# Rescheduling the attention-phase pipeline: query projection one unit earlier, and a new order of Vector-engine score, low-part and side-chain work within each unit

A Trainium2 kernel in raw Bass, reviewed for correctness before it was run.

## The reference

~~~python
import numpy as np
import jax
import jax.numpy as jnp
def _softmax(x, axis=-1):
    return jax.nn.softmax(x, axis=axis)
def _gelu(x):
    return jax.nn.gelu(x, approximate=True)
def _silu(x):
    return jax.nn.silu(x)
def _sigmoid(x):
    return jax.nn.sigmoid(x)
def _layernorm(x, axis=-1, eps=1e-05):
    m = jnp.mean(x, axis=axis, keepdims=True)
    v = jnp.var(x, axis=axis, keepdims=True)
    return (x - m) / jnp.sqrt(v + eps)
def _scatter_add(tgt, idx, src, axis=0):
    return tgt.at[idx].add(src)
def _segment_sum(src, seg, n):
    return jax.ops.segment_sum(src, seg, n)
kernel_name = 'mk_xattn_ffn_d1_seqx_r4_a8d2b6'
def setup_inputs(seed: int=0):
    np.random.seed(seed)
    _w = jnp.asarray
    def _rec_inputs():
        import jax
        import jax.numpy as jnp
        _rk = jax.random.key(seed)
        x = -0.0002928 + 1 * jax.random.normal(jax.random.fold_in(_rk, 1), (16, 256, 256), jnp.float32)
        _lenS = 256 - jax.random.randint(jax.random.fold_in(_rk, 7), (16,), 0, max(1, 256 // 4) + 1, jnp.int32)
        _lenS2 = 77 - jax.random.randint(jax.random.fold_in(_rk, 8), (16,), 0, max(1, 77 // 4) + 1, jnp.int32)
        _ctx_1024P = jax.random.normal(jax.random.fold_in(_rk, 11), (16, 16, 256), jnp.float32)
        _ctx_1024c = jax.random.dirichlet(jax.random.fold_in(_rk, 511), 0.3 * jnp.ones((16,), jnp.float32), (16, 77))
        _ctx_1024t = jnp.einsum('bsk,bkd->bsd', _ctx_1024c, _ctx_1024P)
        _ctx_1024t = _ctx_1024t * jax.lax.rsqrt(jnp.mean(jnp.square(_ctx_1024t)) + 1e-12) * 0.953939
        ctx_1024 = -1.39393e-06 + 0.999914 * (_ctx_1024t + 0.3 * jax.random.normal(jax.random.fold_in(_rk, 611), (16, 77, 256), jnp.float32))
        return (x, ctx_1024)
    x, ctx_1024 = _rec_inputs()
    def _L0_xattn_setup():
        import jax, jax.numpy as jnp
        import numpy as np
        D_MODEL = 256
        H = 16
        D_K = D_MODEL // H
        key = jax.random.key(seed)
        ks = jax.random.split(key, 11)
        B, S = (2, 512)
        scale = 1.0 / np.sqrt(D_MODEL)
        inp = {'q': jax.random.normal(ks[0], (B, S, D_MODEL), jnp.float32), 'k': jax.random.normal(ks[1], (B, S, D_MODEL), jnp.float32), 'v': jax.random.normal(ks[2], (B, S, D_MODEL), jnp.float32), 'w_q': jax.random.normal(ks[3], (D_MODEL, D_MODEL), jnp.float32) * scale, 'b_q': jnp.zeros((D_MODEL,), jnp.float32), 'w_k': jax.random.normal(ks[4], (D_MODEL, D_MODEL), jnp.float32) * scale, 'b_k': jnp.zeros((D_MODEL,), jnp.float32), 'w_v': jax.random.normal(ks[5], (D_MODEL, D_MODEL), jnp.float32) * scale, 'b_v': jnp.zeros((D_MODEL,), jnp.float32), 'w_o': jax.random.normal(ks[6], (D_MODEL, D_MODEL), jnp.float32) * scale, 'b_o': jnp.zeros((D_MODEL,), jnp.float32)}
        return inp
    _L0_xattn_all = _L0_xattn_setup()
    _L0_xattn_in = {k: v for k, v in _L0_xattn_all.items() if k in ('w_q', 'b_q', 'w_k', 'b_k', 'w_v', 'b_v', 'w_o', 'b_o')}
    del _L0_xattn_all
    def _L0_ffn_setup():
        import jax, jax.numpy as jnp
        import numpy as np
        NUM_EXPERTS = 8
        TOP_K = 2
        key = jax.random.key(seed)
        k1, k2, k3, k4, k5 = jax.random.split(key, 5)
        B, S, D, F = (4, 512, 256, 1024)
        return {'hidden_states': jax.random.normal(k1, (B, S, D), dtype=jnp.float32), 'router_w': jax.random.normal(k2, (D, NUM_EXPERTS), dtype=jnp.float32) * 0.02, 'gate_w': jax.random.normal(k3, (NUM_EXPERTS, D, F), dtype=jnp.float32) * 0.02, 'up_w': jax.random.normal(k4, (NUM_EXPERTS, D, F), dtype=jnp.float32) * 0.02, 'down_w': jax.random.normal(k5, (NUM_EXPERTS, F, D), dtype=jnp.float32) * 0.02}
    _L0_ffn_all = _L0_ffn_setup()
    _L0_ffn_in = {k: v for k, v in _L0_ffn_all.items() if k in ('router_w', 'gate_w', 'up_w', 'down_w')}
    del _L0_ffn_all
    return {'x': x, 'ctx_1024': ctx_1024, 'L0_xattn_w_q': _L0_xattn_in['w_q'], 'L0_xattn_b_q': _L0_xattn_in['b_q'], 'L0_xattn_w_k': _L0_xattn_in['w_k'], 'L0_xattn_b_k': _L0_xattn_in['b_k'], 'L0_xattn_w_v': _L0_xattn_in['w_v'], 'L0_xattn_b_v': _L0_xattn_in['b_v'], 'L0_xattn_w_o': _L0_xattn_in['w_o'], 'L0_xattn_b_o': _L0_xattn_in['b_o'], 'L0_ffn_router_w': _L0_ffn_in['router_w'], 'L0_ffn_gate_w': _L0_ffn_in['gate_w'], 'L0_ffn_up_w': _L0_ffn_in['up_w'], 'L0_ffn_down_w': _L0_ffn_in['down_w']}
def reference(x, ctx_1024, L0_xattn_w_q, L0_xattn_b_q, L0_xattn_w_k, L0_xattn_b_k, L0_xattn_w_v, L0_xattn_b_v, L0_xattn_w_o, L0_xattn_b_o, L0_ffn_router_w, L0_ffn_gate_w, L0_ffn_up_w, L0_ffn_down_w):
    import jax
    import jax.numpy as jnp
    def _L0_xattn_ref(q, k, v, w_q, b_q, w_k, b_k, w_v, b_v, w_o, b_o):
        import jax, jax.numpy as jnp
        import numpy as np
        D_MODEL = 256
        H = 16
        D_K = D_MODEL // H
        B, S, _ = q.shape
        def proj(x, w, b):
            y = jnp.einsum('bsd,ed->bse', x, w) + b
            return y.reshape(B, -1, H, D_K).transpose(0, 2, 1, 3)
        qh = proj(q, w_q, b_q)
        kh = proj(k, w_k, b_k)
        vh = proj(v, w_v, b_v)
        scores = jnp.einsum('bhqd,bhkd->bhqk', qh, kh) / jnp.sqrt(jnp.float32(D_K))
        attn = jax.nn.softmax(scores, axis=-1)
        ctx = jnp.einsum('bhqk,bhkd->bhqd', attn, vh)
        ctx = ctx.transpose(0, 2, 1, 3).reshape(B, -1, D_MODEL)
        return jnp.einsum('bsd,ed->bse', ctx, w_o) + b_o
    def _L0_ffn_ref(hidden_states, router_w, gate_w, up_w, down_w):
        import jax, jax.numpy as jnp
        import numpy as np
        NUM_EXPERTS = 8
        TOP_K = 2
        B, S, D = hidden_states.shape
        x = hidden_states.reshape(-1, D)
        T = x.shape[0]
        logits = x @ router_w
        probs = jax.nn.softmax(logits.astype(jnp.float32), axis=-1)
        top_w, top_i = jax.lax.top_k(probs, TOP_K)
        top_w = top_w.astype(x.dtype)
        cw = jnp.zeros((T, NUM_EXPERTS), dtype=x.dtype)
        cw = cw.at[jnp.arange(T)[:, None], top_i].set(top_w)
        out = jnp.zeros_like(x)
        for e in range(NUM_EXPERTS):
            h = jax.nn.silu(x @ gate_w[e]) * (x @ up_w[e])
            out = out + cw[:, e:e + 1] * (h @ down_w[e])
        return out.reshape(B, S, D)
    x = x + _L0_xattn_ref(_layernorm(x, axis=-1), ctx_1024, ctx_1024, L0_xattn_w_q, L0_xattn_b_q, L0_xattn_w_k, L0_xattn_b_k, L0_xattn_w_v, L0_xattn_b_v, L0_xattn_w_o, L0_xattn_b_o)
    x = x + _L0_ffn_ref(_layernorm(x, axis=-1), L0_ffn_router_w, L0_ffn_gate_w, L0_ffn_up_w, L0_ffn_down_w)
    return x
_drawn_inputs = setup_inputs
def setup_inputs(seed=0):
    import zlib
    import numpy as np
    out = dict(_drawn_inputs(seed))
    spreads = {'L0_xattn_b_q': (0.0, 0.391),
     'L0_xattn_b_k': (0.0, 0.8),
     'L0_xattn_b_v': (0.0, 0.1),
     'L0_xattn_b_o': (0.0, 0.1)}
    factors = {'L0_ffn_router_w': 8.0,
     'L0_ffn_gate_w': 7.765,
     'L0_ffn_up_w': 7.673,
     'L0_ffn_down_w': 7.684}
    for name, (base, spread) in spreads.items():
        noise = np.random.default_rng([zlib.crc32(name.encode()), seed]).standard_normal(out[name].shape)
        drawn = base * np.exp(spread * noise) if base else spread * noise
        out[name] = jnp.asarray(drawn.astype(out[name].dtype))
    for name, factor in factors.items():
        out[name] = (out[name] * factor).astype(out[name].dtype)
    return out
~~~

## The kernel before

This version passed the check below.

Parts that the change does not touch are left out, as marked.

~~~python
from contextlib import ExitStack
import numpy as np
import concourse.bass as bass
from concourse import mybir
from concourse.alu_op_type import AluOpType as ALU
F32 = mybir.dt.float32
F16 = mybir.dt.float16
I32 = mybir.dt.int32
U32 = mybir.dt.uint32
ACT = mybir.ActivationFunctionType
AX = mybir.AxisListType
P = 128
B, S, D = 16, 256, 256
KS = 77
H, DK = 16, 16
E, F = 8, 1024
T = B * S
KC = D // P
NT = S // P
FC = F // P
HG = 4
UNITS = NT * H // HG
VW = DK + 1
EPS = 1e-5
WS = 32.0
S_SCALE = 1.0 / (WS * WS * 4.0)
H_DOWN = 1.0 / 256.0
TS = 256
PAD = 2 * TS
REGION = T + PAD
RW = D + E + 1
WCOLS = 3 * KC * F
PIECE = 512
PIECES = WCOLS // PIECE
STEPS = FC // 2
RSQRT_SEED = 0x5F3759DF
LN_STEPS = 1 + 3 + 9 + 1
LOW_ON_ACT = (1, 2, 3, 4, 5, 6)
ROUTE = 3
STAGES = 6
SCATTER = 2 * NT * 16
LOW = -3.0e38
class At:
    def __init__(self, plus, reg=None, times=0):
        self.plus, self.reg, self.times = plus, reg, times
    def __add__(self, n):
        return At(self.plus + n, self.reg, self.times)
    def __sub__(self, n):
        return self + (-n)
    def value(self, per, k=0):
        n = per * self.plus + k
        return n if self.reg is None else self.reg * (per * self.times) + n
def after(eng, sem, value):
    if not isinstance(value, int) or value > 0:
        eng.wait_ge(sem, value)
def apart(eng, passed):
    eng.sem_inc(passed, 1)
def build(nc, x, ctx_t, w_q, b_q, w_k, b_k, w_v, b_v, w_o, b_o, router_w, gate_w, up_w, down_w, out):
    rows_dram = nc.dram_tensor("expert_rows", (E * REGION, RW), F32, kind="Internal").ap()
    x_tiles = x.rearrange("(b t p) d -> b p t d", t=NT, p=P)
    out_tiles = out[0:T, :].rearrange("(b t p) d -> b p t d", t=NT, p=P)
    with ExitStack() as stack:
        def sb(name, shape, dt=F32):
            return stack.enter_context(nc.sbuf_tensor(name, shape, dt))
        def bank(name):
            return stack.enter_context(nc.psum_tensor(name, [P, 512], F32))
        def sem(name):
            return stack.enter_context(nc.semaphore(name))
# ... lines 69 to 91 left out
        bo = sb("bo", [P, D])
        xin = sb("xin", [P, NT, D])
        xn = sb("xn", [P, NT, D])
        ln_stats = sb("ln_stats", [P, 2 * NT, 6])
# ... lines 96 to 111 left out
        v_parts = sb("v_parts", [KS, 2, 2, H, VW], F16)
        row_max = sb("row_max", [P, 2, HG])
        probs = sb("probs", [P, 2, HG, KS])
        pt_hi = sb("pt_hi", [KS, 2, HG * P], F16)
        pt_lo = sb("pt_lo", [KS, 2, HG * P], F16)
        inv_sum = sb("inv_sum", [P, H])
        att = sb("att", [P, NT, D])
        at_hi = sb("at_hi", [P, KC, S], F16)
        at_lo = sb("at_lo", [P, KC, S], F16)
        xres = sb("xres", [P, NT, D])
        x2 = sb("x2", [P, NT, D])
        x2n = sb("x2n", [P, NT, D])
        x2t = sb("x2t", [P, KC, 2, S], F16)
# ... lines 125 to 162 left out
        banks = [bank(f"bank{n}") for n in range(8)]
        ps_score = [banks[0], banks[1]]
        ps_probs = [banks[2], banks[3]]
        ps_att, ps_a, ps_r, ps_c = banks[4:8]
# ... lines 167 to 182 left out
        const_ready = sem("const_ready")
        x_in = sem("x_in")
        xres_in = sem("xres_in")
        cx_in = sem("cx_in")
# ... lines 187 to 201 left out
        s_made = sem("s_made")
        max_ready = sem("max_ready")
        shifted = sem("shifted")
        exp_ready = sem("exp_ready")
# ... lines 206 to 217 left out
        xb_ready = sem("xb_ready")
        x2_ready = sem("x2_ready")
        x_summed = sem("x_summed")
        x2_summed = sem("x2_summed")
        ln = sem("ln")
        x2n_ready = sem("x2n_ready")
# ... lines 224 to 268 left out
        def batches(eng, body):
            for first in range(STAGES):
                body(*[At(first - stage) if first >= stage else None for stage in range(STAGES)])
            with eng.Fori(0, (B - STAGES) // 2) as k:
                for odd in range(2):
                    body(*[At(STAGES + odd - stage, k, 2) for stage in range(STAGES)])
            for first in range(B, B + STAGES - 1):
                body(*[At(first - stage) if first - stage < B else None for stage in range(STAGES)])
        def unit(c, b, a, u):
            at, v = (c, u + UNITS) if u < 0 else (b, u) if u < UNITS else (a, u - UNITS)
            return (at, v) if at else None
        def low_done(eng, i, u):
            back, v = divmod(u, UNITS)
            on_act = v in LOW_ON_ACT
            done = [w for w in range(v + 1) if (w in LOW_ON_ACT) == on_act]
            per = len(LOW_ON_ACT) if on_act else UNITS - len(LOW_ON_ACT)
            after(eng, lo_by_act if on_act else lo_by_dve, i.value(per, per * back + len(done)))
        def of_act(u):
            return len([w for w in LOW_ON_ACT if w <= u])
        def experts(eng, body):
            with eng.Fori(0, E // 2) as pair:
# ... lines 290 to 295 left out
        def _(sp):
            for n, w in enumerate((w_q, w_k, w_v, w_o)):
                sp.dma_start(w_stage[:, n, :, :], w.rearrange("(c p) e -> p c e", p=P)).then_inc(w_in, 16)
            sp.dma_start(xin[:], x_tiles[0]).then_inc(x_in, 16)
            sp.dma_start(cx[:], ctx_t[0].rearrange("(c p) k -> p c k", p=P)).then_inc(cx_in, 16)
            sp.dma_start(bq[:], b_q).then_inc(r_in, 16)
# ... lines 302 to 307 left out
            def load_a(j):
                after(sp, xn_ready, j.value(NT))
                sp.dma_start(xin[:], x_tiles[bass.ds(j.value(1), 1)].rearrange("a p t d -> p (a t) d")).then_inc(x_in, 16)
                after(sp, cx_lo_ready, j.value(1))
                sp.dma_start(cx[:], ctx_t[bass.ds(j.value(1), 1)].rearrange("a (c p) k -> p (a c) k", p=P)).then_inc(cx_in, 16)
            def store_c(j):
                after(sp, x2_ready, j.value(1, 1))
                sp.dma_start(out_tiles[bass.ds(j.value(1), 1)].rearrange("a p t d -> p (a t) d"), x2[:]).then_inc(x2_out, 16)
            def load_c(j):
                after(sp, x2_ready, j.value(1))
                sp.dma_start(xres[:], x_tiles[bass.ds(j.value(1), 1)].rearrange("a p t d -> p (a t) d")).then_inc(xres_in, 16)
            load_a(At(1))
# ... lines 320 to 356 left out
        def _(pe):
            def three(dst, a_hi, a_lo, b_hi, b_lo, chunks):
                for c in range(chunks):
                    pe.matmul(dst, a_hi(c), b_hi(c), start=c == 0, stop=False)
                    pe.matmul(dst, a_hi(c), b_lo(c), start=False, stop=False)
                    mm = pe.matmul(dst, a_lo(c), b_hi(c), start=False, stop=c == chunks - 1)
                return mm
            def turn_x(j):
                after(pe, xn_ready, j.value(NT, NT))
# ... lines 366 to 370 left out
            def project_kv(j):
# ... lines 372 to 377 left out
                three(ps_a[0:KS, KC * KS:KC * KS + D], lambda c: cx_hi[:, c, :], lambda c: cx_lo[:, c, :],
                      lambda c: w_hi[:, 2, c, :], lambda c: w_lo[:, 2, c, :], KC).then_inc(kv_made, 1)
            def project_q(j):
                after(pe, xt_lo_ready, j.value(1, 1))
                for m in range(KC):
# ... lines 383 to 386 left out
            def score(i, par, u):
# ... lines 388 to 393 left out
                after(pe, shifted, i.value(UNITS, u - 1))
                keys = [k_diag[:, par, l, m, half * HG:(half + 1) * HG, :].rearrange("p h k -> p (h k)") for l in range(2)]
                three(ps_score[u % 2][:, 0:HG * KS],
                      lambda c: q_hi[:, par, m, t * P:(t + 1) * P], lambda c: q_lo[:, par, m, t * P:(t + 1) * P],
                      lambda c: keys[0], lambda c: keys[1], 1).then_inc(s_made, 1)
            def turn_probs(i, u):
                after(pe, exp_ready, i.value(UNITS, u + 1))
                low_done(pe, i, u - 2)
                for h in range(HG):
                    mm = pe.matmul(ps_probs[u % 2][0:KS, h * P:(h + 1) * P], probs[:, u % 2, h, :], ident[:], is_transpose=True,
                                   start=h == 0, stop=h == HG - 1)
                mm.then_inc(p_turned, 1)
            def take_high(i, u):
# ... lines 407 to 409 left out
            def weigh_values(i, par, u):
# ... lines 411 to 415 left out
                low_done(pe, i, u)
                for g in range(HG):
                    h = v * HG + g
                    mm = three(ps_att[:, h * VW:(h + 1) * VW],
                               lambda c: pt_hi[:, u % 2, g * P:(g + 1) * P], lambda c: pt_lo[:, u % 2, g * P:(g + 1) * P],
                               lambda c: v_parts[:, par, 0, h, :], lambda c: v_parts[:, par, 1, h, :], 1)
                mm.then_inc(pv_made, 1)
            def turn_att(j):
                after(pe, att_ready, j.value(NT, NT))
                after(pe, x2_ready, j.value(1))
                for t in range(NT):
                    for c in range(KC):
                        mm = pe.transpose(ps_c[:, c * S + t * P:c * S + (t + 1) * P], att[:, t, c * P:(c + 1) * P], ident[:])
                mm.then_inc(at_turned, 1)
            def project_o(j):
                after(pe, at_lo_ready, j.value(1, 1))
                for t in range(NT):
                    mm = three(ps_c[:, t * D:(t + 1) * D],
                               lambda c: at_hi[:, c, t * P:(t + 1) * P], lambda c: at_lo[:, c, t * P:(t + 1) * P],
                               lambda c: w_hi[:, 3, c, :], lambda c: w_lo[:, 3, c, :], KC)
                mm.then_inc(o_made, 1)
            def turn_x2(r, par):
                after(pe, row_ready, r.value(2, 2))
                after(pe, slots_ready, r.value(1))
                parts = rows[:, par, :, 0:D].bitcast(F16)
                for c in range(KC):
                    for l in range(2):
                        for t in range(NT):
                            mm = pe.transpose(ps_x2t[:, c, l, t * P:(t + 1) * P],
                                              parts[:, t, l * D + c * P:l * D + (c + 1) * P], ident16[:])
                mm.then_inc(x2_turned, 1)
            def router(r):
                after(pe, x2t_ready, r.value(1, 1))
                for t in range(NT):
                    mm = three(ps_logits[:, t, :],
                               lambda c: x2t[:, c, 0, t * P:(t + 1) * P], lambda c: x2t[:, c, 1, t * P:(t + 1) * P],
                               lambda c: r_hi[:, c, :], lambda c: r_lo[:, c, :], KC)
                mm.then_inc(logits_made, 1)
            def ranks(r):
                after(pe, both_ready, r.value(1, 1))
                pe.matmul(ps_ranks[0], before[:], both16[:, 0, :], start=True, stop=True)
                pe.matmul(ps_ranks[1], before[:], both16[:, 1, :], start=True, stop=False)
                pe.matmul(ps_ranks[1], ones16[:], both16[:, 0, :], start=False, stop=True)
                pe.matmul(ps_ranks[2], ones16[:], both16[:, 0, :], start=True, stop=False)
                pe.matmul(ps_ranks[2], ones16[:], both16[:, 1, :], start=False, stop=True).then_inc(ranks_made, 1)
            pe.wait_ge(const_ready, 10)
            pe.wait_ge(w_lo_ready, 5)
            def body(n, a, b, c, r, z):
                extra = {0: [(z, ranks)],
                         1: [(a, turn_x), (c, turn_att)],
                         3: [(a, project_q), (c, project_o)],
                         4: [(r, lambda r: turn_x2(r, r.plus % 2))],
                         5: [(r, router)],
                         7: [(n, project_kv)]}
                for u in range(UNITS):
                    if at := unit(c, b, a, u + 2):
                        score(at[0], at[0].plus % 2, at[1])
                    if (at := unit(c, b, a, u - 1)) and at[1] in LOW_ON_ACT:
                        take_high(*at)
                    if at := unit(c, b, a, u - 2):
                        weigh_values(at[0], at[0].plus % 2, at[1])
                    if b:
                        turn_probs(b, u)
                    for at, stage in extra.get(u, []):
                        if at:
                            stage(at)
            batches(pe, body)
            def turn_rows(g):
                pe.wait_ge(raw_in, g * 16 + 16)
                parts = raw[:, :, 0:D].bitcast(F16)
                for c in range(KC):
                    for s in range(2):
                        for l in range(2):
                            mm = pe.transpose(ps_xt[c][:, l, s * P:(s + 1) * P],
                                              parts[:, s, l * D + c * P:l * D + (c + 1) * P], ident16[:])
                mm.then_inc(xg_turned, 1)
            def gate_up(g, parity, s):
                if s == 0:
                    pe.wait_ge(xg_act, g + 1)
                    pe.wait_ge(xg_vec, g + 1)
                if s >= 2:
                    pe.wait_ge(h_ready, g * STEPS + (s - 1))
                for k in range(2):
                    f = 2 * s + k
                    for m, dst in ((0, ps_gate[s % 2]), (1, ps_up[s % 2])):
                        at = lambda c: m * KC * F + c * F + f * P
                        mm = three(dst[:, k * TS:(k + 1) * TS],
                                   lambda c: e_hi[:, parity, at(c):at(c) + P], lambda c: e_lo[:, parity, at(c):at(c) + P],
# ... lines 504 to 542 left out
        def _(act):
# ... lines 544 to 549 left out
            def split_x(j):
                after(act, xt_turned, j.value(1, 1))
                after(act, q_made, j.value(1))
                act.activation(xt_hi[:].rearrange("p c s -> p (c s)"), ps_a[:], ACT.Copy).then_inc(xt_hi_ready, 1)
            def split_q(j, par):
                after(act, q_made, j.value(1, 1))
                after(act, s_made, j.value(UNITS, -UNITS))
                for m in range(KC):
                    act.activation(q_hi[:, par, m, :], ps_a[:, m * S:(m + 1) * S], ACT.Identity,
                                   bias=bq32[:, m:m + 1]).then_inc(q_hi_ready, 1)
            def exponentials(i, u):
                after(act, shifted, i.value(UNITS, u + 1))
                act.activation(probs[:, u % 2, :, :], probs[:, u % 2, :, :], ACT.Exp, scale=S_SCALE).then_inc(exp_ready, 1)
            def split_probs(i, u):
                after(act, p_turned, i.value(UNITS, u + 1))
                after(act, pv_made, i.value(UNITS, u - 1))
                act.activation(pt_hi[:, u % 2, :], ps_probs[u % 2][0:KS, :], ACT.Copy).then_inc(pt_hi_ready, 1)
            def split_att(j):
                after(act, at_turned, j.value(1, 1))
                after(act, o_made, j.value(1))
                act.activation(at_hi[:].rearrange("p c s -> p (c s)"), ps_c[:], ACT.Copy).then_inc(at_hi_ready, 1)
            def copy_x2(r):
                after(act, x2_turned, r.value(1, 1))
                act.activation(x2t[:].rearrange("p c l s -> p (c l s)"), ps_x2t[:].rearrange("p c l s -> p (c l s)"),
                               ACT.Copy).then_inc(x2t_ready, 1)
            def router_exp(r):
                after(act, shift_ready, r.value(1, 1))
                act.activation(expl[:], expl[:], ACT.Exp, scale=1.0 / WS).then_inc(expl_ready, 1)
            def low_probs(i, u):
                after(act, p_rest, i.value(len(LOW_ON_ACT), of_act(u)))
                act.activation(pt_lo[:, u % 2, :], ps_probs[u % 2][0:KS, :], ACT.Copy).then_inc(lo_by_act, 1)
            def norm(j, which, src, dst, used, per, ready, m):
                after(act, ln, m.value(LN_STEPS, LN_STEPS))
                after(act, used, j.value(per))
                for t in range(NT):
                    at = which * NT + t
                    act.activation(dst[:, t, :], src[:, t, :], ACT.Identity, bias=ln_bias[:, at:at + 1],
                                   scale=ln_rstd[:, at:at + 1]).then_inc(ready, 1)
            def body(n, a, b, c, r, z):
                m = a or (r and r + 3)
                extra = {0: [(a, lambda j: norm(j, 0, xin, xn, xt_turned, 1, xn_ready, m))],
                         1: [(a, split_x), (c, split_att)],
                         2: [(r, lambda j: norm(j, 1, x2, x2n, row_ready, 2, x2n_ready, m))],
                         4: [(a, lambda j: split_q(j, j.plus % 2)), (r, copy_x2)],
                         7: [(r, router_exp)]}
                for u in range(UNITS):
                    if b:
                        split_probs(b, u)
                    if (at := unit(c, b, a, u - 1)) and at[1] in LOW_ON_ACT:
                        low_probs(*at)
                    if at := unit(c, b, a, u + 1):
                        exponentials(*at)
                    for at, stage in extra.get(u, []):
                        if at:
                            stage(at)
            batches(act, body)
            def split_weights(e, parity, n):
                cols = slice(n * PIECE, (n + 1) * PIECE)
                act.activation(e_hi[:, parity, cols], e_stage[:, cols], ACT.Copy, scale=WS).then_inc(e_hi_ready, 1)
            act.wait_ge(e_in, 48)
            for n in range(PIECES):
                split_weights(0, 0, n)
            act.wait_ge(e_lo_ready, PIECES)
            load_expert(act, 1)
            act.wait_ge(xg_turned, 1)
            act.activation(xg[:, 0, :, :], ps_xt[0], ACT.Copy).then_inc(xg_act, 1)
            def silu_step(g, s):
                act.wait_ge(gu_made, g * STEPS + (s + 1))
                if s == STEPS - 1:
                    act.wait_ge(xg_turned, g + 2)
                    act.activation(xg[:, 0, :, :], ps_xt[0], ACT.Copy).then_inc(xg_act, 1)
                act.activation(g_act[:, s % 2, :], ps_gate[s % 2][:], ACT.Silu, scale=1.0 / WS).then_inc(silu_ready, 1)
                act.wait_ge(h_ready, g * STEPS + (s + 1))
                act.activation(h_hi[:, 2 * s:2 * s + 2, :].rearrange("p f t -> p (f t)"), h_full[:, s % 2, :],
                               ACT.Copy).then_inc(h_hi_ready, 1)
            def tile(g, e, parity, prepare):
                for n, s in enumerate((1, 2, 3, 0)):
                    silu_step(g if s else g + 1, s)
                    if prepare:
                        if n == 0:
                            act.wait_ge(e_in, e * 48 + 96)
# ... lines 631 to 642 left out
        def _(dve):
            def twos(ap):
                return ap.unsqueeze(2)
            for n in range(4):
                dve.wait_ge(w_hi_ready, n + 1)
# ... lines 648 to 659 left out
            dve.wait_ge(bias_ready, 6)
            def sum_x(j, which, src, come, per, ready):
                after(dve, come, j.value(per, per))
                for t in range(NT):
                    ins = dve.bn_stats(ln_stats[:, which * NT + t, :], src[:, t, :])
                ins.then_inc(ready, 1)
            def statistics(m, n, c):
                cols = slice(0 if n else NT, 2 * NT if c else NT)
                var, tmp, rstd, bias, mv = ln_var[:, cols], ln_tmp[:, cols], ln_rstd[:, cols], ln_bias[:, cols], ln_mv[:, cols, :]
# ... lines 669 to 675 left out
                if n:
                    after(dve, x_summed, n.value(1, 1))
                if c:
                    after(dve, x2_summed, c.value(1, 1))
                apart(dve, passed)
                for at in range(2 * NT)[cols]:
# ... lines 682 to 696 left out
                for _ in range(3):
                    yield
                    settle()
                    step(dve.tensor_tensor(tmp, rstd, rstd, ALU.mult))
                    yield
                    settle()
                    step(dve.scalar_tensor_tensor(tmp, tmp, -0.5, var, ALU.mult, ALU.mult))
                    yield
                    settle()
                    step(dve.scalar_tensor_tensor(rstd, tmp, 1.5, rstd, ALU.add, ALU.mult))
                yield
                settle()
                step(dve.scalar_tensor_tensor(bias, mv[:, :, 0], -1.0, rstd, ALU.mult, ALU.mult))
                assert done == LN_STEPS
            def low_x(j):
                after(dve, xt_hi_ready, j.value(1, 1))
                dve.tensor_tensor(xt_lo[:].rearrange("p c s -> p (c s)"), ps_a[:], xt_hi[:].rearrange("p c s -> p (c s)"),
                                  ALU.subtract).then_inc(xt_lo_ready, 1)
            def full_kv(j):
                after(dve, kv_made, j.value(1, 1))
                after(dve, k_part, j.value(2))
                after(dve, v_part, j.value(2))
                for m in range(KC):
                    dve.tensor_scalar(k_full[:, m, :], ps_a[:, m * KS:(m + 1) * KS], bk32[:, m:m + 1], None,
                                      ALU.add).then_inc(kv_full, 1)
                dve.tensor_tensor(v_full[:], ps_a[0:KS, KC * KS:KC * KS + D], bv32[:], ALU.add).then_inc(kv_full, 1)
            def spread_keys(j, par):
                after(dve, k_part, j.value(2, 2))
                heads = P // DK
                dve.tensor_tensor(k_diag[:, par, 0], k_parts[:, 0].unsqueeze(2).broadcast_to([P, KC, heads, KS]),
                                  head_mask[:].unsqueeze(1).unsqueeze(3).broadcast_to([P, KC, heads, KS]),
                                  ALU.mult).then_inc(kd_hi_ready, 1)
            def low_q(j, par):
                after(dve, q_hi_ready, j.value(KC, KC))
                for m in range(KC):
                    dve.scalar_tensor_tensor(q_lo[:, par, m, :], ps_a[:, m * S:(m + 1) * S], bq32[:, m:m + 1],
                                             q_hi[:, par, m, :], ALU.add, ALU.subtract).then_inc(q_lo_ready, 1)
            def shift(i, u, between):
                after(dve, s_made, i.value(UNITS, u + 1))
                scores = ps_score[u % 2][:, 0:HG * KS].rearrange("p (h k) -> p h k", h=HG)
                dve.tensor_reduce(row_max[:, u % 2, :], scores, AX.X, ALU.max).then_inc(max_ready, 1)
                between()
                after(dve, max_ready, i.value(UNITS, u + 1))
                after(dve, p_turned, i.value(UNITS, u - 1))
                dve.tensor_tensor(probs[:, u % 2, :, :], scores, twos(row_max[:, u % 2, :]).broadcast_to([P, HG, KS]),
                                  ALU.subtract).then_inc(shifted, 1)
                between()
            def low_probs(i, u):
                after(dve, pt_hi_ready, i.value(UNITS, u + 1))
                dve.tensor_tensor(pt_lo[:, u % 2, :], ps_probs[u % 2][0:KS, :], pt_hi[:, u % 2, :],
                                  ALU.subtract).then_inc(lo_by_dve, 1)
            def normalize(i, t):
                heads = ps_att[:, 0:H * VW].rearrange("p (h w) -> p h w", h=H)
                after(dve, pv_made, i.value(UNITS, (t + 1) * UNITS // NT))
                dve.reciprocal(inv_sum[:], heads[:, :, DK]).then_inc(inv_ready, 1)
                after(dve, inv_ready, i.value(NT, t + 1))
                after(dve, at_turned, i.value(1))
                dve.tensor_tensor(att[:, t, :].rearrange("p (h w) -> p h w", h=H), heads[:, :, 0:DK],
                                  twos(inv_sum[:]).broadcast_to([P, H, DK]), ALU.mult).then_inc(att_ready, 1)
            def low_att(j):
                after(dve, at_hi_ready, j.value(1, 1))
                dve.tensor_tensor(at_lo[:].rearrange("p c s -> p (c s)"), ps_c[:], at_hi[:].rearrange("p c s -> p (c s)"),
                                  ALU.subtract).then_inc(at_lo_ready, 1)
            def residual(j):
                after(dve, o_made, j.value(1, 1))
                after(dve, xb_ready, j.value(1, 1))
                after(dve, x2_out, j.value(16))
                after(dve, x2n_ready, j.value(NT))
                dve.scalar_tensor_tensor(x2[:].rearrange("p t d -> p (t d)"), ps_c[:], 1.0 / (WS * WS),
                                         xres[:].rearrange("p t d -> p (t d)"), ALU.mult, ALU.add).then_inc(x2_ready, 1)
            def wide(ap):
                return ap.unsqueeze(2).broadcast_to([P, NT, E])
            def route_top(r):
                done = 0
                def step(ins):
                    nonlocal done
                    ins.then_inc(route, 1)
                    done += 1
                def settle():
                    after(dve, route, r.value(ROUTE, done))
                after(dve, logits_made, r.value(1, 1))
                apart(dve, passed)
                for t in range(NT):
                    ins = dve.max(top[:, t, :], ps_logits[:, t, :])
                step(ins)
                yield
# ... lines 783 to 789 left out
                settle()
                step(dve.tensor_tensor(pick[:], expert_f[:].unsqueeze(1).unsqueeze(2).broadcast_to([P, NT, 2, E]),
                                       top_at[:, :, 0:2].unsqueeze(3).broadcast_to([P, NT, 2, E]), ALU.is_equal))
                yield
                settle()
                dve.tensor_tensor(both16[:], pick[:, :, 0, :], pick[:, :, 1, :], ALU.add).then_inc(both_ready, 1)
            def combine_weights(r, par):
                after(dve, expl_ready, r.value(1, 1))
                done = 0
                def step(ins):
                    nonlocal done
                    ins.then_inc(route_w, 1)
                    done += 1
                step(dve.tensor_reduce(prob_sum[:], expl[:], AX.X, ALU.add))
                yield
                after(dve, route_w, r.value(3, done))
# ... lines 806 to 811 left out
                after(dve, route_w, r.value(3, done))
                after(dve, row_ready, r.value(2, 2))
                dve.tensor_tensor(rows[:, par, :, D:D + E], weight[:], expl[:], ALU.mult).then_inc(cw_ready, 1)
            def take_slots(r, par):
                after(dve, ranks_made, r.value(1, 1))
                done = 0
                def step(ins):
                    nonlocal done
                    ins.then_inc(route_s, 1)
                    done += 1
                def settle():
                    after(dve, route_s, r.value(4, done))
                step(dve.tensor_tensor(slot[:], ps_rank_pair, next_row[:].unsqueeze(1).broadcast_to([P, NT, E]), ALU.add))
                yield
                settle()
                step(dve.tensor_tensor(next_row[:], ps_ranks[NT], next_row[:], ALU.add))
                yield
                settle()
                step(dve.tensor_tensor(slot_of[:], pick[:], slot[:].unsqueeze(2).broadcast_to([P, NT, 2, E]), ALU.mult))
                yield
                settle()
                step(dve.tensor_reduce(slot_f[:], slot_of[:], AX.X, ALU.add))
                yield
                settle()
                dve.tensor_copy(slot_u[:, par, :, :], slot_f[:]).then_inc(slots_ready, 1)
            def body(n, a, b, c, r, z):
                m = n or (c and c + 3)
                under_way = []
                def between():
                    for chain in under_way:
                        next(chain, None)
                def finish(chain):
                    for _ in chain:
                        pass
                def start(chain):
                    under_way.append(chain)
                slots_chain = take_slots(z, z.plus % 2) if z else None
                extra = {0: [(a, full_kv), (z, lambda j: start(combine_weights(j, j.plus % 2)))],
                         1: [(c, lambda j: normalize(j, 1)), (z, lambda j: start(slots_chain))],
                         2: [(a, low_x), (c, low_att)],
                         3: [(n, lambda j: sum_x(j, 0, xin, x_in, 16, x_summed)),
                             (a, lambda j: spread_keys(j, j.plus % 2))],
                         4: [(c, residual), (c, lambda j: sum_x(j, 1, x2, x2_ready, 1, x2_summed)),
                             (m, lambda j: start(statistics(j, n, c)))],
                         5: [(a, lambda j: low_q(j, j.plus % 2)), (b, lambda j: normalize(j, 0))],
                         6: [(z, lambda j: finish(slots_chain)), (r, lambda j: start(route_top(j)))]}
                for u in range(UNITS):
                    if at := unit(c, b, a, u + 1):
                        shift(*at, between)
                    for at, stage in extra.get(u, []):
                        if at:
                            stage(at)
                            between()
                    if (at := unit(c, b, a, u - 1)) and at[1] not in LOW_ON_ACT:
                        low_probs(*at)
                        between()
                while under_way:
                    under_way = [chain for chain in under_way if next(chain, False) is None]
            batches(dve, body)
            dve.wait_ge(slots_ready, B)
            done = 0
            def step(ins):
                nonlocal done
                ins.then_inc(counted, 1)
                done += 1
                dve.wait_ge(counted, done)
            step(dve.tensor_copy(count_f[:], region_i[0:1, :]))
            step(dve.tensor_tensor(count_f[:], next_row[0:1, :], count_f[:], ALU.subtract))
            step(dve.tensor_scalar(tiles_f[:], count_f[:], float(TS - 1), 1.0 / TS, ALU.add, ALU.mult))
            step(dve.tensor_scalar(tiles_f[:], tiles_f[:], (TS - 1) / (2.0 * TS), 2.0, ALU.subtract, ALU.max))
            dve.tensor_copy(tiles_i[:], tiles_f[:]).then_inc(tables_ready, 1)
            dve.tensor_copy(pad_i[:], next_row[0:1, :]).then_inc(tables_ready, 1)
            dve.wait_ge(tables_ready, 2)
            step(dve.tensor_copy(tiles_g[:], tiles_i[:]))
            step(dve.memset(base_a[:], 0.0))
            step(dve.tensor_copy(base_a[:, 1:E], tiles_g[:, 0:E - 1]))
            src, dst = base_a, base_b
            for by in (1, 2, 4):
                step(dve.tensor_copy(dst[:, 0:by], src[:, 0:by]))
                step(dve.tensor_tensor(dst[:, by:E], src[:, by:E], src[:, 0:E - by], ALU.add))
                src, dst = dst, src
            dve.tensor_copy(base_i[:], src[:]).then_inc(tables_ready, 1)
            step(dve.tensor_scalar(rest_f[:], tiles_g[:], -1.0, None, ALU.add))
            dve.tensor_copy(rest_i[:], rest_f[:]).then_inc(tables_ready, 1)
            dve.tensor_tensor(last_i[:], src[:], rest_f[:], ALU.add).then_inc(tables_ready, 1)
            dve.wait_ge(tables_ready, 5)
            def low_weights(e, parity, n):
                cols = slice(n * PIECE, (n + 1) * PIECE)
                dve.wait_ge(e_hi_ready, e * PIECES + (n + 1))
                dve.scalar_tensor_tensor(e_lo[:, parity, cols], e_stage[:, cols], WS, e_hi[:, parity, cols],
                                         ALU.mult, ALU.subtract).then_inc(e_lo_ready, 1)
            dve.memset(w_row[:], 0.0).then_inc(raw_free, 1)
            dve.memset(y_sb[:], 0.0).then_inc(y_ready, 1)
            for n in range(PIECES):
# ... lines 906 to 946 left out
        def _(pool):
# ... lines 948 to 985 left out
            def split_kv(j, par):
# ... lines 987 to 998 left out
                pool.tensor_tensor(v_parts[:, par, 1, :, 0:DK], v_heads, v_parts[:, par, 0, :, 0:DK], ALU.subtract).then_inc(v_part, 1)
            def spread_keys(j, par):
                after(pool, k_part, j.value(2, 2))
                heads = P // DK
                pool.tensor_tensor(k_diag[:, par, 1], k_parts[:, 1].unsqueeze(2).broadcast_to([P, KC, heads, KS]),
                                   head_mask[:].unsqueeze(1).unsqueeze(3).broadcast_to([P, KC, heads, KS]),
                                   ALU.mult).then_inc(kd_lo_ready, 1)
            def add_bias(j):
                after(pool, xres_in, j.value(16, 16))
                pool.tensor_tensor(xres[:], xres[:], bo[:].unsqueeze(1).broadcast_to([P, NT, D]), ALU.add).then_inc(xb_ready, 1)
            def make_rows(j, par):
                after(pool, x2n_ready, j.value(NT, NT))
# ... lines 1011 to 1029 left out
            def body(n, a, b, c, r, z):
                if a:
                    split_kv(a, a.plus % 2)
                if r:
                    make_rows(r, r.plus % 2)
                if a:
                    spread_keys(a, a.plus % 2)
                if n:
                    split_cx(n)
                if z:
                    scatter(z, z.plus % 2)
                if b:
                    add_bias(b)
# ... lines 1043 to 1057 left out
def kernel(**inputs):
# ... lines 1059 to 1075 left out
    args = [nc.dram_tensor(n, a.shape, mybir.dt.from_np(a.dtype), kind="ExternalInput").ap() for n, a in arrays.items()]
    args.append(nc.dram_tensor("out_0", (T + TS, D), F32, kind="ExternalOutput").ap())
    build(nc, *args)
    result = run_bass_kernel_spmd(nc, [arrays], core_ids=[0])
    return result.results[0]["out_0"][0:T].reshape(B, S, D)
~~~

## The change

The change shortens the critical path of each attention unit. The Vector engine's score step is split into `maximum` and `shift`, so that low parts, `low_x`, `sum_x` and `residual` can run while the row maximum completes. `project_q`, `split_q` and `low_q` each move one unit earlier. Stages are sorted into `inner` (before the subtraction) and `outer` (after it), and the interleaved chains for combine weights, slots, layer norm and routing get their own `starts` table.

~~~diff
--- before.py
+++ after.py
@@ -462,9 +462,10 @@
             pe.wait_ge(w_lo_ready, 5)
             def body(n, a, b, c, r, z):
                 extra = {0: [(z, ranks)],
                          1: [(a, turn_x), (c, turn_att)],
-                         3: [(a, project_q), (c, project_o)],
+                         2: [(a, project_q)],
+                         3: [(c, project_o)],
                          4: [(r, lambda r: turn_x2(r, r.plus % 2))],
                          5: [(r, router)],
                          7: [(n, project_kv)]}
                 for u in range(UNITS):
@@ -589,9 +590,10 @@
                 m = a or (r and r + 3)
                 extra = {0: [(a, lambda j: norm(j, 0, xin, xn, xt_turned, 1, xn_ready, m))],
                          1: [(a, split_x), (c, split_att)],
                          2: [(r, lambda j: norm(j, 1, x2, x2n, row_ready, 2, x2n_ready, m))],
-                         4: [(a, lambda j: split_q(j, j.plus % 2)), (r, copy_x2)],
+                         3: [(a, lambda j: split_q(j, j.plus % 2))],
+                         4: [(r, copy_x2)],
                          7: [(r, router_exp)]}
                 for u in range(UNITS):
                     if b:
                         split_probs(b, u)
@@ -730,18 +732,18 @@
                 after(dve, q_hi_ready, j.value(KC, KC))
                 for m in range(KC):
                     dve.scalar_tensor_tensor(q_lo[:, par, m, :], ps_a[:, m * S:(m + 1) * S], bq32[:, m:m + 1],
                                              q_hi[:, par, m, :], ALU.add, ALU.subtract).then_inc(q_lo_ready, 1)
-            def shift(i, u, between):
+            def scores(u):
+                return ps_score[u % 2][:, 0:HG * KS].rearrange("p (h k) -> p h k", h=HG)
+            def maximum(i, u):
                 after(dve, s_made, i.value(UNITS, u + 1))
-                scores = ps_score[u % 2][:, 0:HG * KS].rearrange("p (h k) -> p h k", h=HG)
-                dve.tensor_reduce(row_max[:, u % 2, :], scores, AX.X, ALU.max).then_inc(max_ready, 1)
-                between()
+                dve.tensor_reduce(row_max[:, u % 2, :], scores(u), AX.X, ALU.max).then_inc(max_ready, 1)
+            def shift(i, u):
                 after(dve, max_ready, i.value(UNITS, u + 1))
                 after(dve, p_turned, i.value(UNITS, u - 1))
-                dve.tensor_tensor(probs[:, u % 2, :, :], scores, twos(row_max[:, u % 2, :]).broadcast_to([P, HG, KS]),
+                dve.tensor_tensor(probs[:, u % 2, :, :], scores(u), twos(row_max[:, u % 2, :]).broadcast_to([P, HG, KS]),
                                   ALU.subtract).then_inc(shifted, 1)
-                between()
             def low_probs(i, u):
                 after(dve, pt_hi_ready, i.value(UNITS, u + 1))
                 dve.tensor_tensor(pt_lo[:, u % 2, :], ps_probs[u % 2][0:KS, :], pt_hi[:, u % 2, :],
                                   ALU.subtract).then_inc(lo_by_dve, 1)
@@ -845,27 +847,44 @@
                         pass
                 def start(chain):
                     under_way.append(chain)
                 slots_chain = take_slots(z, z.plus % 2) if z else None
-                extra = {0: [(a, full_kv), (z, lambda j: start(combine_weights(j, j.plus % 2)))],
-                         1: [(c, lambda j: normalize(j, 1)), (z, lambda j: start(slots_chain))],
-                         2: [(a, low_x), (c, low_att)],
-                         3: [(n, lambda j: sum_x(j, 0, xin, x_in, 16, x_summed)),
-                             (a, lambda j: spread_keys(j, j.plus % 2))],
-                         4: [(c, residual), (c, lambda j: sum_x(j, 1, x2, x2_ready, 1, x2_summed)),
-                             (m, lambda j: start(statistics(j, n, c)))],
-                         5: [(a, lambda j: low_q(j, j.plus % 2)), (b, lambda j: normalize(j, 0))],
-                         6: [(z, lambda j: finish(slots_chain)), (r, lambda j: start(route_top(j)))]}
+                inner = {2: [(a, low_x)],
+                         3: [(n, lambda j: sum_x(j, 0, xin, x_in, 16, x_summed))],
+                         4: [(c, residual)]}
+                outer = {0: [(a, full_kv)],
+                         1: [(c, lambda j: normalize(j, 1))],
+                         2: [(c, low_att)],
+                         3: [(a, lambda j: spread_keys(j, j.plus % 2))],
+                         4: [(c, lambda j: sum_x(j, 1, x2, x2_ready, 1, x2_summed)), (a, lambda j: low_q(j, j.plus % 2))],
+                         5: [(b, lambda j: normalize(j, 0))],
+                         6: [(z, lambda j: finish(slots_chain))]}
+                starts = {0: [(z, lambda j: start(combine_weights(j, j.plus % 2)))],
+                          2: [(z, lambda j: start(slots_chain))],
+                          5: [(m, lambda j: start(statistics(j, n, c)))],
+                          7: [(r, lambda j: start(route_top(j)))]}
                 for u in range(UNITS):
-                    if at := unit(c, b, a, u + 1):
-                        shift(*at, between)
-                    for at, stage in extra.get(u, []):
+                    for at, stage in starts.get(u, []):
+                        if at:
+                            stage(at)
+                    following = unit(c, b, a, u + 1)
+                    if following:
+                        maximum(*following)
+                        between()
+                    if (at := unit(c, b, a, u - 1)) and at[1] not in LOW_ON_ACT:
+                        low_probs(*at)
+                        between()
+                    for at, stage in inner.get(u, []):
                         if at:
                             stage(at)
                             between()
-                    if (at := unit(c, b, a, u - 1)) and at[1] not in LOW_ON_ACT:
-                        low_probs(*at)
+                    if following:
+                        shift(*following)
                         between()
+                    for at, stage in outer.get(u, []):
+                        if at:
+                            stage(at)
+                            between()
                 while under_way:
                     under_way = [chain for chain in under_way if next(chain, False) is None]
             batches(dve, body)
             dve.wait_ge(slots_ready, B)
~~~

## The check

The check is the build for the chip, then a run in the instruction-level simulator with its race detector on. The run must end, and the outputs must be finite and agree with the reference within bounds. The ways it can end:

A. it passes
B. a data race: two accesses to the same memory (SBUF, PSUM or DRAM) that nothing orders, a PSUM bank conflict among them
C. a semaphore race: a wait that different increments can meet, or an increment or clear that is not ordered with a wait and can change what the wait sees
D. deadlock or hang: instructions wait on each other for ever, whether the build finds the cycle, the simulator stops, or the run times out
E. NaN or inf turns up in an output or on the way
F. wrong values: finite, but they differ from the reference by more than the check allows
G. a read of memory that was never written or still holds another tile's data, or an access out of bounds
H. the build refuses the kernel: no space, an operand or instruction that the hardware rules do not allow, or a check of the builder such as low-precision accumulation
I. the chip stops the program with an error

## The review, before the run

**Query path, bank `ps_a`.** The order is `turn_x` (PE u=1), `split_x` (ACT u=1), `low_x` (DVE inner 2), `project_q` (PE u=2), `split_q` (ACT u=3), `low_q` (DVE outer 4). Each link has its wait: `xt_turned`, `xt_hi_ready`, `xt_lo_ready`, `q_made`, `q_hi_ready`. `low_x` now precedes `shift(b,3)`, but it needs only PE and ACT work of u=1. There is no cycle. `q_hi[par]` is guarded by `s_made` at `j.value(UNITS, -UNITS)`.

**Scores.** `maximum(u+1)` needs the score that PE issued at u-1. `shift` waits on `max_ready` and `p_turned`. PE reuses `ps_score` only after `shifted`, which also protects `row_max`. Safe.

**`low_probs` moved earlier.** Units 0 and 7 need `split_probs` of ACT u=0, and of u=7 in the previous trip. Neither depends on the shift that now follows. `pt_lo` is protected through ACT's `pv_made` wait.

**`residual` before `shift(b,5)`.** It needs `project_o` (PE u=3), `norm(r)` (ACT u=2), an older store and an older bias add. None needs unit 5. `statistics` still starts after both sums.

**Slots chain against PE.** `turn_x2` at PE u=4 waits for `slots_ready` of the same trip's z. In turn, `normalize(b,0)` at DVE u=5 waits for PE u=5. The chain needs five advances from u=2.
- With all stages live they are maximum, `low_x`, shift, `low_att` and the u=3 maximum, so it ends in time.
- Trip 17 (no n, no a) ends at the u=3 shift.
- Trip 18 (no b) reaches `finish` at u=6 with no DVE wait on later PE work.

No deadlock.

**Side chains in the drain: least trust.** `starts` stages are no longer followed by `between()`; the old table called it after every stage, including `start(...)`. `expl` has one buffer. `combine_weights(z)` reads it in its first and fourth advances. `route_top(r)` overwrites it with new shifted logits, and ACT's `router_exp` then writes it in place. Nothing in `route_top` waits for `cw_ready`; whether the two are kept apart depends on issue order.

In live trips, and in 17 and 18, combine finishes well before u=7.

Trip 19 has only r=15 and z=14. `following` is always None, and only `outer[6]` fires.
- Old order: start combine, advance 1; start slots, advance 2; finish slots, advance 3; start routing, advance 4. Combine's final read came before routing's first instruction.
- New order: the first advance is the `between()` after `finish(slots_chain)` at u=6. Routing starts at u=7 with combine at step 1. The closing `while under_way` loop then alternates:
  - pass 1: combine 2, routing 1 (`dve.max`);
  - pass 2: combine 3, routing 2;
  - pass 3: combine's final `dve.tensor_tensor(rows[...], weight[:], expl[:], ALU.mult)`, then routing 3.

`route_w` counts three steps per batch, which agrees with four advances for combine.

The subtraction into `expl` is in omitted lines, as routing advance 2 or 3. It needs only `top`, so directly after `max` is the natural place. There, pass 2 overwrites batch 14's exponentials before pass 3 reads them. The final product waits only on `route_w` and `row_ready`, so the new Vector write is unordered with it. So is ACT's in-place exponential, released by `shift_ready`. The Trainium skill page "VectorE: DVE Perf Modes" says that the drain between Vector instructions does not make such a read-after-write safe. The race detector should stop there; without it, batch 14's combine weights would be wrong.

If the subtraction is advance 3, it is issued just after the final read.

**Other checks.** Trip 20 has no routing. `pick` is consumed by `finish(slots_chain)` before routing starts. The `slot_u` reuse is ordered through `ranks_made` back to `row_ready`. Shapes, dtypes and per-batch increment counts are unchanged.

Chances: A 27%, B 59%, C 1%, D 4%, E 1%, F 6%, G 1%, H 1%, I 0%.
Forecast: B.

## The result

The version failed with a data race.

~~~text
RaceCondition: Single-core race (core 0)
READ(expl) without proper synchronization with prior op WRITE(expl) which is Activation instruction #517, but this READ is only synchronized with Activation instructions through #516.
Prior Instruction I-4363 : ACT Activation wait:S[shift_ready]>=16 out=[dt.float32@expl_set:[[16, 128], [1, 16]]] in=[dt.float32@expl_set:[[16, 128], [1, 16]], 0, 0.03125, 0] func=ActivationFunctionType.Exp  update:S[expl_ready]++1
Current Instruction I-6099 : DVE TensorTensor wait:S[row_ready]>=30 out=[dt.float32@rows_set+256:[[1060, 128], [265, 2], [1, 8]]] in=[dt.float32@weight_set:[[16, 128], [1, 16]], dt.float32@expl_set:[[16, 128], [1, 16]]] op=AluOpType.mult  update:S[cw_ready]++1
~~~

## The repair

A later version passed the same check. Against the failing version:

~~~diff
--- before.py
+++ after.py
@@ -841,30 +841,31 @@
                 under_way = []
                 def between():
                     for chain in under_way:
                         next(chain, None)
                 def finish(chain):
                     for _ in chain:
                         pass
                 def start(chain):
                     under_way.append(chain)
+                weights_chain = combine_weights(z, z.plus % 2) if z else None
                 slots_chain = take_slots(z, z.plus % 2) if z else None
                 inner = {2: [(a, low_x)],
                          3: [(n, lambda j: sum_x(j, 0, xin, x_in, 16, x_summed))],
                          4: [(c, residual)]}
                 outer = {0: [(a, full_kv)],
                          1: [(c, lambda j: normalize(j, 1))],
                          2: [(c, low_att)],
                          3: [(a, lambda j: spread_keys(j, j.plus % 2))],
                          4: [(c, lambda j: sum_x(j, 1, x2, x2_ready, 1, x2_summed)), (a, lambda j: low_q(j, j.plus % 2))],
                          5: [(b, lambda j: normalize(j, 0))],
-                         6: [(z, lambda j: finish(slots_chain))]}
-                starts = {0: [(z, lambda j: start(combine_weights(j, j.plus % 2)))],
+                         6: [(z, lambda j: finish(weights_chain)), (z, lambda j: finish(slots_chain))]}
+                starts = {0: [(z, lambda j: start(weights_chain))],
                           2: [(z, lambda j: start(slots_chain))],
                           5: [(m, lambda j: start(statistics(j, n, c)))],
                           7: [(r, lambda j: start(route_top(j)))]}
                 for u in range(UNITS):
                     for at, stage in starts.get(u, []):
                         if at:
                             stage(at)
                     following = unit(c, b, a, u + 1)
                     if following:
~~~

## Which parts matter

Each of these was run through the same check:

- only the part of the repair at lines 850 to 850 (from `slots_chain = take_slots(z, z.plus % 2) if z else None`) of the failing version: failed with a data race, as before

## Why

**The fault.** `expl` is one buffer for all batches. `combine_weights` reads it first in `step(dve.tensor_reduce(prob_sum[:], expl[:], AX.X, ALU.add))` and last in the product that increments `cw_ready`. Between these, `route_top` of the next batch must not release ACT's `act.activation(expl[:], expl[:], ACT.Exp, scale=1.0 / WS)`. No printed wait enforces that. Only the order in which the Vector program is written kept the two apart.

The change broke that order in one drain trip. In the old loop every stage, `start(...)` included, was followed by `between()`. In the new loop the `starts` stages are not.

**Which batches.** The reader waits for `row_ready` >= 30. From `r.value(2, 2)` that is 2·14 + 2, so it is z=14. The offset `rows_set+256` is `par` 0, which agrees. The writer waits for `shift_ready` >= 16, which is batch 15. r=15 and z=14 meet only in trip 19, where n, a, b and c are all None.

**Trip 19, old order.** The four calls of `between()` followed start combine, start slots, finish slots and start routing. `under_way` is walked in order, so combine's fourth advance, its product, came just before routing's first.

**Trip 19, new order.** `following` is None in every unit, and only `outer[6]` fires.
- Combine gets its first advance after `finish(slots_chain)`.
- `route_top` starts at u=7.
- The closing `while under_way` loop then alternates: combine 2, routing 1; combine 3, routing 2; combine 4, the product.

ACT can be a prior writer only if batch 15's `shift_ready` increment was issued before the product. The visible first advance of `route_top` holds only `dve.max`. So the subtraction into `expl`, in omitted lines, must sit in advance 2, assuming that it raises `shift_ready`.

**The numbers 516 and 517.** The printed ACT stages give 32 activations per batch, 512 over 16 batches. With five set-up activations (left out, inferred from `w_lo_ready` 5), the last `router_exp` is #517 and batch 15's `copy_x2` is #516. `route_top` waits for `logits_made`, and `router` waited for `x2t_ready`. That covers #516; nothing before the product covers #517.

**The repair.** `(z, lambda j: finish(weights_chain))` in `outer[6]` exhausts combine before routing is started at u=7. The product is therefore issued before batch 15's subtraction, and ACT is released only after that. This is a cure: it restores the right order rather than hiding the report. In fuller trips combine has already ended, and the call does nothing.

`start(weights_chain)` is needed with it. Had `starts` kept its own `combine_weights(...)`, `finish` would run a second copy and count `route_w` and `cw_ready` twice.

The line `weights_chain = combine_weights(z, z.plus % 2) if z else None` only builds an unstarted generator. The run with that part alone (line 850) failed as before, so it cures nothing by itself, though the other two lines need the name. Those two lines were not run apart from it.

The moves of `project_q`, `split_q` and `low_q`, and the split into `maximum` and `shift`, stay in the passing version and are not the cause.

**Not settled.** The omitted lines of `route_top` and `combine_weights` are not shown, nor is how far the activation had got when the product read.

## On a chip

It can do harm on a chip: batch 15's subtraction into `expl` precedes batch 14's product in the Vector program, so that product takes another batch's data and writes wrong combine weights into `rows` wherever the subtraction or the activation has landed by then; with no wait between them, how much has landed depends on timing. This rests on the code's order as deduced from the tool message, and on the Trainium skill page "TensorE: Matmul & The Clock Gate", which states that the Vector queue is strictly first-in, first-out; no chip run is shown.

## The review in hindsight

The forecast was right, and so were the buffer, the trip and the pair of batches. The deciding step was to replay the generators in the drain: "Trip 19 has only r=15 and z=14. `following` is always None, and only `outer[6]` fires." Counting advances under the old and new tables showed the product moving from before routing's first advance to after its second.

The one open point was whether the omitted subtraction is advance 2 or 3. The review named both cases and chose the likelier; the message bears that out.

One argument needs a caution. It cited the rule that the drain between Vector instructions does not make a read-after-write safe. The rule holds, and it leaves open which value the product reads, but it does not point to the remedy. Here the reader wanted the older value, so even a wait between the subtraction and the product would have left batch 14 with wrong data. The unordered ACT write, which the review named second, is the access that the tool reported.

## What to carry to other kernels

When interleaved instruction chains share a single buffer and only issue order separates them, recount the advances of each chain after any change to the places that advance it. Do this for the fill and drain trips too, where most stages are absent and the advances they supplied vanish. Finish the older reader explicitly before the newer writer may start, as the repair does, rather than rely on enough advances having happened. Finishing a chain only issues its instructions, so check as well that the older read is ordered before any write that must follow it, whichever engine makes it.
